# A change to a kernel

A Trainium2 kernel in raw Bass. Each change is traced through the code before it is run; then its result is given, and at the end why.

## The inputs

The reference program's inputs, by name, type and shape:

~~~text
x: float32 [4096, 512]
adj: int32 [4096, 4096]
L0_gnn_Wq: float32 [512, 512]
L0_gnn_bq: float32 [512]
L0_gnn_Wk: float32 [512, 512]
L0_gnn_bk: float32 [512]
L0_gnn_Wv: float32 [512, 512]
L0_gnn_bv: float32 [512]
L0_gnn_Wo: float32 [512, 512]
L0_gnn_bo: float32 [512]
L0_gnn_W1: float32 [2048, 512]
L0_gnn_b1: float32 [2048]
L0_gnn_W2: float32 [512, 2048]
L0_gnn_b2: float32 [512]
L0_gnn_ln1_g: float32 [512]
L0_gnn_ln1_b: float32 [512]
L0_gnn_ln2_g: float32 [512]
L0_gnn_ln2_b: float32 [512]
~~~

## The kernel

This version passes the check below. Parts that the changes do not touch are left out, as marked.

~~~python
import numpy as np
import concourse.bass as bass
from concourse import mybir
from contextlib import ExitStack
F32 = mybir.dt.float32
I32 = mybir.dt.int32
U32 = mybir.dt.uint32
ALU = mybir.AluOpType
ACT = mybir.ActivationFunctionType
AX = mybir.AxisListType
P = 128
N = 4096
D = 512
H = 8
DK = D // H
F = 2048
EPS = 1e-5
SCALE = DK ** -0.5
CD = D // P
CF = F // P
T = N // P
G = 512
NG = N // G
TG = G // P
CK = 4
KEYS = CK * P
MASKED = -8e9
RESET = 1e30
ITEMS = T * (N // KEYS)
TAB_KV, TAB_ADJ, TAB_REL, TAB_ROW, TAB_KEEP, TAB_RST, TAB = 0, 4, 8, 12, 13, 14, 16
def project_qkv(nc, xT, wT, b_q, b_k, b_v, q_tab, kv_tab):
    with ExitStack() as ctx:
        sb = lambda name, shape, dt=F32: ctx.enter_context(nc.sbuf_tensor(f"qkv_{name}", shape, dt))
        sem = lambda name: ctx.enter_context(nc.semaphore(f"qkv_{name}"))
        w = [sb(f"w_{n}", [P, CD, D]) for n in "qkv"]
        bq = sb("bq", [P, CD])
        bkv = sb("bkv", [P, 2, D])
        x = [sb(f"x_{b}", [P, CD, G]) for b in range(2)]
        q = [sb(f"q_{b}", [P, TG, CD, P]) for b in range(2)]
        kv = [sb(f"kv_{b}", [P, TG, 2, D]) for b in range(2)]
        q_ps = ctx.enter_context(nc.psum_tensor("qkv_q_ps", [P, 4, G], F32))
        kv_ps = ctx.enter_context(nc.psum_tensor("qkv_kv_ps", [P, 4, D], F32))
        w_in = sem("w_in")
        x_in = [sem(f"x_in_{b}") for b in range(2)]
        q_out = [sem(f"q_out_{b}") for b in range(2)]
        kv_out = [sem(f"kv_out_{b}") for b in range(2)]
        q_sum, q_done = sem("q_sum"), sem("q_done")
        kv_sum, kv_done = sem("kv_sum"), sem("kv_done")
        block = ctx.enter_context(nc.Block())
        @block.sync
        def _(sp):
            for n in range(3):
                sp.dma_start(w[n][:, :, :], wT[n].rearrange("(c p) o -> p c o", p=P)).then_inc(w_in, 16)
            sp.dma_start(bq[:, :], b_q).then_inc(w_in, 16)
            for n, b in enumerate((b_k, b_v)):
                sp.dma_start(bkv[:, n, :], b.rearrange("(a o) -> a o", a=1).broadcast_to([P, D])).then_inc(w_in, 16)
            def load(g, b):
                sp.dma_start(x[b][:, :, :], xT[:, bass.ds(g * G, G)].rearrange("(c p) n -> p c n", p=P)).then_inc(x_in[b], 16)
            def store(g, b):
                sp.wait_ge(q_done, (g + 1) * CD)
                sp.dma_start(q_tab[bass.ds(g * G, G), :].rearrange("(t p) f -> p t f", p=P),
                             q[b][:, :, :, :].rearrange("p t c q -> p t (c q)")).then_inc(q_out[b], 16)
                sp.wait_ge(kv_done, (g + 1) * 2 * TG)
                sp.dma_start(kv_tab[bass.ds(g * G, G), :].rearrange("(t p) f -> p t f", p=P),
                             kv[b][:, :, :, :].rearrange("p t c q -> p t (c q)")).then_inc(kv_out[b], 16)
            load(0, 0)
            load(1, 1)
            with sp.Fori(0, NG // 2 - 1) as pair:
                g2 = pair * 2
                for b in range(2):
                    store(g2 + b, b)
                    load(g2 + b + 2, b)
            for b in range(2):
                store(NG - 2 + b, b)
            for b in range(2):
                sp.wait_ge(q_out[b], 16 * NG // 2)
                sp.wait_ge(kv_out[b], 16 * NG // 2)
        @block.tensor
        def _(pe):
            pe.wait_ge(w_in, 16 * 6)
            def group(g, b, half):
                pe.wait_ge(x_in[b], half)
                for c in range(CD):
                    if not (isinstance(g, int) and g == 0):
                        pe.wait_ge(q_done, g * CD + c - 3)
                    for i in range(CD):
                        mm = pe.matmul(q_ps[:, c, :], w[0][:, i, c * P:(c + 1) * P], x[b][:, i, :],
                                       start=i == 0, stop=i == CD - 1)
                    mm.then_inc(q_sum, 1)
                for t in range(TG):
                    for n in range(2):
                        at = 2 * t + n
                        if at >= 4 or not (isinstance(g, int) and g == 0):
                            pe.wait_ge(kv_done, g * 2 * TG + at - 3)
                        for i in range(CD):
                            mm = pe.matmul(kv_ps[:, at % 4, :], x[b][:, i, t * P:(t + 1) * P], w[1 + n][:, i, :],
                                           start=i == 0, stop=i == CD - 1)
                        mm.then_inc(kv_sum, 1)
            for b in range(2):
                group(b, b, 16)
            with pe.Fori(1, NG // 2) as pair:
                g2 = pair * 2
                for b in range(2):
                    group(g2 + b, b, g2 * 8 + 16)
        @block.scalar
        def _(act):
            act.wait_ge(w_in, 16 * 6)
            def group(g, b, stored):
                if stored is not None:
                    act.wait_ge(q_out[b], stored)
                for c in range(CD):
                    act.wait_ge(q_sum, g * CD + c + 1)
                    act.activation(q[b][:, :, c, :], q_ps[:, c, :].rearrange("p (t q) -> p t q", q=P),
                                   ACT.Identity, bias=bq[:, c:c + 1]).then_inc(q_done, 1)
            for b in range(2):
                group(b, b, None)
            with act.Fori(1, NG // 2) as pair:
                g2 = pair * 2
                for b in range(2):
                    group(g2 + b, b, g2 * 8)
        @block.vector
        def _(dve):
            dve.wait_ge(w_in, 16 * 6)
            def group(g, b, stored):
                if stored is not None:
                    dve.wait_ge(kv_out[b], stored)
                for at in range(2 * TG):
                    dve.wait_ge(kv_sum, g * 2 * TG + at + 1)
                    dve.tensor_tensor(kv[b][:, at // 2, at % 2, :], kv_ps[:, at % 4, :], bkv[:, at % 2, :],
                                      ALU.add).then_inc(kv_done, 1)
            for b in range(2):
                group(b, b, None)
            with dve.Fori(1, NG // 2) as pair:
                g2 = pair * 2
                for b in range(2):
                    group(g2 + b, b, g2 * 8)
def attend(nc, tab, adj_tab, q_tab, kv_tab, ctx_out, ident_in, iota_in, items):
    with ExitStack() as ctx:
        sb = lambda name, shape, dt=F32: ctx.enter_context(nc.sbuf_tensor(f"att_{name}", shape, dt))
        two = lambda name, shape, dt=F32: [sb(f"{name}_{b}", shape, dt) for b in range(2)]
        ps = lambda name, shape: ctx.enter_context(nc.psum_tensor(f"att_{name}", shape, F32))
        sem = lambda name: ctx.enter_context(nc.semaphore(f"att_{name}"))
        ident = sb("ident", [P, P])
        iota = sb("iota", [P, P])
        item = two("item", [P, TAB], I32)
        kv = two("kv", [P, CK, 2 * D])
        adj = two("adj", [P, CK, P], I32)
        qT = two("qT", [P, CD, P])
        maskT = two("maskT", [P, CK, P])
        mask = two("mask", [P, KEYS])
        kT = two("kT", [P, CD, KEYS])
        s = two("s", [P, H, KEYS])
        NPT = 3
        pT = sb("pT", [P, NPT, CK, P])
        gmax = two("gmax", [P, H])
        mold = sb("mold", [P, H])
        mrun = sb("mrun", [P, H])
# ... lines 158 to 167 left out
        pT_ps = ps("pT_ps", [P, 2, KEYS])
        o_ps = ps("o_ps", [P, 2, D])
        const_in = sem("const_in")
        item_in = [sem(f"item_in_{b}") for b in range(2)]
        kv_in = [sem(f"kv_in_{b}") for b in range(2)]
        adj_in = [sem(f"adj_in_{b}") for b in range(2)]
        q_in = [sem(f"q_in_{b}") for b in range(2)]
        ctx_stored = sem("ctx_stored")
        maskT_done = sem("maskT_done")
        tr_done = sem("tr_done")
        tr_read = sem("tr_read")
        s_done = sem("s_done")
        s_read = sem("s_read")
        stat_done = sem("stat_done")
# ... lines 182 to 185 left out
        pv_done = sem("pv_done")
        o_done = sem("o_done")
        c_done = sem("c_done")
        init = sem("init")
        chain = sem("chain")
        block = ctx.enter_context(nc.Block())
        def known(i, least):
            return isinstance(i, int) and i < least
        def uses(i, b):
            return 16 * (i // 2 + 1) if isinstance(i, int) else (i - b) * 8 + 16
        @block.sync
        def _(sp):
            sp.dma_start(ident[:, :], ident_in).then_inc(const_in, 16)
            sp.dma_start(iota[:, :], iota_in).then_inc(const_in, 16)
            def load(i, b):
                if not known(i, 2):
                    sp.wait_ge(c_done, i - 1)
                    sp.wait_ge(ctx_stored, (i - 1) * 16)
                sp.dma_start(item[b][:, :], tab[bass.ds(i * P, P), :]).then_inc(item_in[b], 16)
            for b in range(2):
                load(b, b)
            with sp.Fori(0, items // 2) as pair:
                i2 = pair * 2
                for b in range(2):
                    load(i2 + b + 2, b)
        @block.gpsimd
        def _(pool):
            def gather(out, src, b, col):
                return pool.indirect_dma_start(out=out, out_offset=None, in_=src,
                                               in_offset=bass.IndirectOffsetOnAxis(ap=item[b][:, col:col + 1].bitcast(U32), axis=0))
            def load(i, b):
                pool.wait_ge(item_in[b], uses(i, b))
                if not known(i, 2):
                    pool.wait_ge(maskT_done, i - 1)
                for c in range(CK):
                    gather(adj[b][:, c, :], adj_tab, b, TAB_ADJ + c).then_inc(adj_in[b], 16)
                if not known(i, 2):
                    pool.wait_ge(s_done, (i - 1) * H)
                gather(qT[b][:, :, :].rearrange("p c q -> p (c q)"), q_tab, b, TAB_ROW).then_inc(q_in[b], 16)
                if not known(i, 2):
                    pool.wait_ge(pv_done, (i - 1) * H)
                for c in range(CK):
                    gather(kv[b][:, c, :], kv_tab, b, TAB_KV + c).then_inc(kv_in[b], 16)
            def store(i, b):
                pool.wait_ge(c_done, i + 1)
                pool.indirect_dma_start(out=ctx_out, out_offset=bass.IndirectOffsetOnAxis(ap=item[b][:, TAB_ROW:TAB_ROW + 1].bitcast(U32), axis=0),
                                        in_=cout[b][:, :], in_offset=None).then_inc(ctx_stored, 16)
                pool.wait_ge(ctx_stored, (i + 1) * 16)
            for b in range(2):
                load(b, b)
            with pool.Fori(0, items // 2) as pair:
                i2 = pair * 2
                for b in range(2):
                    store(i2 + b, b)
                    load(i2 + b + 2, b)
        @block.tensor
        def _(pe):
            pe.wait_ge(const_in, 32)
            def tr(a, b, n):
                at = a * 5 + n
                if n == 0:
                    pe.wait_ge(maskT_done, a + 1)
                if n == 1:
                    pe.wait_ge(kv_in[b], CK * uses(a, b))
                if not (isinstance(at, int) and at < 2):
                    pe.wait_ge(tr_read, at - 1)
                bank = (b + n) % 2
                for c in range(CK):
                    src = maskT[b][:, c, :] if n == 0 else kv[b][:, c, (n - 1) * P:n * P]
                    mm = pe.transpose(tr_ps[:, bank, c * P:(c + 1) * P], src, ident[:, :])
                mm.then_inc(tr_done, 1)
            def scores(a, b, h):
                if h == 0:
                    pe.wait_ge(q_in[b], uses(a, b))
                if h % 2 == 0:
                    pe.wait_ge(tr_read, a * 5 + h // 2 + 2)
                at = a * H + h
                if not (isinstance(at, int) and at < 2):
                    pe.wait_ge(s_read, at - 1)
                r = (h % 2) * DK
                pe.matmul(s_ps[:, h % 2, :], qT[b][r:r + DK, h // 2, :], kT[b][r:r + DK, h // 2, :],
                          start=True, stop=True).then_inc(s_done, 1)
            def probT(i, b, h):
                at = i * H + h
# ... lines 270 to 274 left out
                mm.then_inc(pT_done, 1)
            def values(i, b, h, slot):
                pe.wait_ge(pT_read, i * H + h + 1)
                if h == 0 and not known(i, 2):
                    pe.wait_ge(o_done, i - 1)
                for c in range(CK):
                    mm = pe.matmul(o_ps[:, b, h * DK:(h + 1) * DK], pT[:, slot, c, :],
                                   kv[b][:, c, D + h * DK:D + (h + 1) * DK], start=c == 0, stop=c == CK - 1)
                mm.then_inc(pv_done, 1)
            def step(i, b):
                for n in range(H + 2):
                    if n < 5:
                        tr(i + 1, 1 - b, n)
                    if n < H:
                        probT(i, b, n)
                    if 1 <= n <= H:
                        values(i, b, n - 1, (n - 1) % 2)
                    if n >= 2:
                        scores(i + 1, 1 - b, n - 2)
# ... lines 294 to 304 left out
        def _(act):
            def tr(a, b, n):
                act.wait_ge(tr_done, a * 5 + n + 1)
                if n == 0 and not known(a, 2):
                    act.wait_ge(s_read, (a - 1) * H)
                if n == 1 and not known(a, 2):
                    act.wait_ge(s_done, (a - 1) * H)
                out = mask[b][:, :] if n == 0 else kT[b][:, n - 1, :]
                act.activation(out, tr_ps[:, (b + n) % 2, :], ACT.Copy).then_inc(tr_read, 1)
            def alphas(a, b, half):
                hs = slice(4 * half, 4 * half + 4)
                act.wait_ge(stat_done, 2 * a + half + 1)
                if half == 0 and not known(a, 2):
                    act.wait_ge(o_done, a - 1)
                act.activation(alpha[b][:, hs], mdiff[b][:, hs], ACT.Exp, scale=SCALE).then_inc(alpha_done, 1)
            def probs(a, b, h):
                if h % 4 == 0:
                    alphas(a, b, h // 4)
                act.activation(s[b][:, h, :], s[b][:, h, :], ACT.Exp, bias=negm[b][:, h:h + 1], scale=SCALE,
                               accum_out=gsum[b][:, h:h + 1]).then_inc(p_done, 1)
            def probT(i, b, h, slot):
                at = i * H + h
                act.wait_ge(pT_done, at + 1)
                if not (isinstance(at, int) and at < 2):
                    act.wait_ge(pv_done, at - 1)
                act.activation(pT[:, slot, :, :].rearrange("p c q -> p (c q)"), pT_ps[:, h % 2, :], ACT.Copy)\
                   .then_inc(pT_read, 1)
            def step(i, b):
                for n in range(H + 2):
                    if n < 4:
                        probs(i, b, 4 + n)
                    if n < 5:
                        tr(i + 1, 1 - b, n)
                    if n < H:
                        probT(i, b, n, n % 2)
                    if n >= 6:
                        probs(i + 1, 1 - b, n - 6)
            for n in range(5):
                tr(0, 0, n)
            for h in range(4):
                probs(0, 0, h)
            for b in range(2):
                step(b, b)
            with act.Fori(1, items // 2) as pair:
                i2 = pair * 2
                for b in range(2):
                    step(i2 + b, b)
        @block.vector
        def _(dve):
            dve.memset(mrun[:, :], 0.0).then_inc(init, 1)
            dve.memset(lrun[:, :], 0.0).then_inc(init, 1)
            dve.memset(orun[:, :, :], 0.0).then_inc(init, 1)
            dve.wait_ge(init, 3)
            dve.wait_ge(const_in, 32)
            STAT, MASKS, MERGE = 4, 5, 6
            LINKS = 2 * STAT + MASKS + MERGE
            def link(ins, at):
                ins.then_inc(chain, 1)
                dve.wait_ge(chain, at)
            def masks(a, b, at):
                dve.wait_ge(adj_in[b], CK * uses(a, b))
                if not known(a, 2):
                    dve.wait_ge(tr_done, (a - 2) * 5 + 1)
                for c in range(CK):
                    dve.scalar_tensor_tensor(maskT[b][:, c, :], iota[:, :], item[b][:, TAB_REL + c:TAB_REL + c + 1].bitcast(F32),
                                             adj[b][:, c, :], op0=ALU.is_equal, op1=ALU.add).then_inc(chain, 1)
                dve.wait_ge(chain, at + CK)
                dve.tensor_scalar(maskT[b][:, :, :], maskT[b][:, :, :], 0.0, MASKED, op0=ALU.is_equal, op1=ALU.mult)\
                   .then_inc(maskT_done, 1)
                dve.wait_ge(maskT_done, a + 1)
            def scores(a, b, h):
                if h == 0:
                    dve.wait_ge(tr_read, a * 5 + 1)
                    if not known(a, 2):
                        dve.wait_ge(pT_done, (a - 1) * H)
                dve.wait_ge(s_done, a * H + h + 1)
                dve.tensor_tensor_reduce(out=s[b][:, h, :], in0=s_ps[:, h % 2, :], in1=mask[b][:, :], scale=1.0,
                                         scalar=-3e38, op0=ALU.add, op1=ALU.max,
                                         accum_out=gmax[b][:, h:h + 1]).then_inc(s_read, 1)
            def stats(a, b, half, at):
                hs = slice(4 * half, 4 * half + 4)
                dve.wait_ge(s_read, a * H + 4 * half + 4)
                if half == 0 and not known(a, 2):
                    dve.wait_ge(p_done, (a - 1) * H)
                link(dve.tensor_scalar(mold[:, hs], mrun[:, hs], item[b][:, TAB_KEEP:TAB_KEEP + 1].bitcast(F32),
                                       item[b][:, TAB_RST:TAB_RST + 1].bitcast(F32), op0=ALU.mult, op1=ALU.add), at + 1)
                link(dve.tensor_tensor(mrun[:, hs], mold[:, hs], gmax[b][:, hs], ALU.max), at + 2)
                link(dve.tensor_tensor(mdiff[b][:, hs], mold[:, hs], mrun[:, hs], ALU.subtract), at + 3)
                link(dve.tensor_scalar(negm[b][:, hs], mrun[:, hs], -SCALE, None, op0=ALU.mult), at + 4)
                dve.sem_inc(stat_done, 1)
            def merge(i, b, at):
                dve.wait_ge(p_done, i * H + H)
                dve.wait_ge(alpha_done, 2 * i + 2)
                link(dve.tensor_tensor(lrun[:, :], lrun[:, :], alpha[b][:, :], ALU.mult), at + 1)
                link(dve.tensor_tensor(lrun[:, :], lrun[:, :], gsum[b][:, :], ALU.add), at + 2)
                link(dve.reciprocal(rinv[:, :], lrun[:, :]), at + 3)
                link(dve.tensor_tensor(orun[:, :, :], orun[:, :, :], alpha[b][:, :].unsqueeze(2).broadcast_to([P, H, DK]),
                                       ALU.mult), at + 4)
                dve.wait_ge(pv_done, i * H + H)
                dve.tensor_tensor(orun[:, :, :], orun[:, :, :], o_ps[:, b, :].rearrange("p (h d) -> p h d", d=DK),
                                  ALU.add).then_inc(o_done, 1)
                dve.wait_ge(o_done, i + 1)
                if not known(i, 2):
                    dve.wait_ge(ctx_stored, (i - 1) * 16)
                dve.tensor_tensor(cout[b][:, :].rearrange("p (h d) -> p h d", d=DK), orun[:, :, :],
                                  rinv[:, :].unsqueeze(2).broadcast_to([P, H, DK]), ALU.mult).then_inc(c_done, 1)
                dve.wait_ge(c_done, i + 1)
            PER = 2 * STAT + CK + 4
            FIRST = 2 * CK + 2 * STAT
            def step(i, b):
                at = i * PER + FIRST
                for n in range(2, H + 2):
                    scores(i + 1, 1 - b, n - 2)
                    if n == 5:
                        stats(i + 1, 1 - b, 0, at)
                stats(i + 1, 1 - b, 1, at + STAT)
                merge(i, b, at + 2 * STAT)
                masks(i + 2, b, at + 2 * STAT + 4)
            dve.wait_ge(item_in[0], 16)
            masks(0, 0, 0)
            masks(1, 1, CK)
            for h in range(H):
# ... lines 427 to 435 left out
def feed_forward(nc, x_rows, ctx_rows, woT, w1T, w2T, b_o, b_1, b_2, g_1, be_1, g_2, be_2, ident_in, out):
    with ExitStack() as ctx:
        sb = lambda name, shape, dt=F32: ctx.enter_context(nc.sbuf_tensor(f"ff_{name}", shape, dt))
        sem = lambda name: ctx.enter_context(nc.semaphore(f"ff_{name}"))
        ident = sb("ident", [P, P])
        wo = sb("wo", [P, CD, D])
        w1 = sb("w1", [P, CD, F])
        w2 = sb("w2", [P, CF, D])
        b1 = sb("b1", [P, CF])
        BO, G1, BE1, B2, G2, BE2 = range(6)
        vec = sb("vec", [P, 6, D])
# ... lines 447 to 460 left out
        tr_ps = ctx.enter_context(nc.psum_tensor("ff_tr_ps", [P, 2, G], F32))
        row_ps = ctx.enter_context(nc.psum_tensor("ff_row_ps", [P, 4, D], F32))
        hid_ps = ctx.enter_context(nc.psum_tensor("ff_hid_ps", [P, 2, G], F32))
        w_in = sem("w_in")
        cx_in = [sem(f"cx_in_{b}") for b in range(2)]
        x_in = sem("x_in")
        tr_done, tr_read = sem("tr_done"), sem("tr_read")
        row_done, row_read = sem("row_done"), sem("row_read")
        hid_done, hid_read = sem("hid_done"), sem("hid_read")
        h1_done, ob_done = sem("h1_done"), sem("ob_done")
        var_done, root_done = sem("var_done"), sem("root_done")
        chain = sem("chain")
# ... lines 473 to 475 left out
        first = lambda g: isinstance(g, int) and g == 0
        @block.sync
        def _(sp):
            sp.dma_start(ident[:, :], ident_in).then_inc(w_in, 16)
            sp.dma_start(wo[:, :, :], woT.rearrange("(c p) o -> p c o", p=P)).then_inc(w_in, 16)
            for n, v in enumerate((b_o, g_1, be_1, b_2, g_2, be_2)):
                sp.dma_start(vec[:, n, :], v.rearrange("(a o) -> a o", a=1).broadcast_to([P, D])).then_inc(w_in, 16)
            sp.dma_start(b1[:, :], b_1).then_inc(w_in, 16)
            rows = lambda ap, g: ap[bass.ds(g * G, G), :].rearrange("(t p) f -> p t f", p=P)
            def load(g, b):
                if not (isinstance(g, int) and g < 2):
                    sp.wait_ge(tr_done, (g - 2) * 2 * CD + CD)
                sp.dma_start(cx[b][:, :, :], rows(ctx_rows, g)).then_inc(cx_in[b], 16)
            def load_x(g):
                if not first(g):
                    sp.wait_ge(h1_done, g * TG)
                sp.dma_start(xr[:, :, :], rows(x_rows, g)).then_inc(x_in, 16)
            def store(g):
                sp.wait_ge(ob_done, (g + 1) * TG)
                sp.dma_start(rows(out, g), ob[:, :, :]).then_inc(stored, 16)
            load(0, 0)
            load_x(0)
            sp.dma_start(w1[:, :, :], w1T.rearrange("(c p) o -> p c o", p=P)).then_inc(w_in, 16)
            sp.dma_start(w2[:, :, :], w2T.rearrange("(c p) o -> p c o", p=P)).then_inc(w_in, 16)
            load(1, 1)
            with sp.Fori(0, NG // 2 - 1) as pair:
                g2 = pair * 2
                for b in range(2):
                    load_x(g2 + b + 1)
                    load(g2 + b + 2, b)
                    store(g2 + b)
            load_x(NG - 1)
            store(NG - 2)
            store(NG - 1)
            sp.wait_ge(stored, 16 * NG)
        ROWS = 2 * TG
        def row_at(g, kind, t):
            if kind == 0:
                return t if first(g) else TG + (g - 1) * ROWS + t
            last = isinstance(g, int) and g == NG - 1
            return TG + g * ROWS + (0 if last else TG) + t
        @block.tensor
        def _(pe):
            pe.wait_ge(w_in, 16 * 11)
            def tr(at, src, c):
                if not (isinstance(at, int) and at < 2):
                    pe.wait_ge(tr_read, at - 1)
                for t in range(TG):
                    mm = pe.transpose(tr_ps[:, c % 2, t * P:(t + 1) * P], src[:, t, c * P:(c + 1) * P], ident[:, :])
                mm.then_inc(tr_done, 1)
            def attn_rows(g, b):
                pe.wait_ge(cx_in[b], 16 * (g // 2 + 1) if isinstance(g, int) else (g - b) * 8 + 16)
                for c in range(CD):
                    tr(g * 2 * CD + c, cx[b], c)
                pe.wait_ge(tr_read, g * 2 * CD + CD)
                for t in range(TG):
                    if not (first(g) and t < 2):
                        pe.wait_ge(row_read, row_at(g, 0, t) - 1)
                    for i in range(CD):
                        mm = pe.matmul(row_ps[:, t % 2, :], cxT[:, i, t * P:(t + 1) * P], wo[:, i, :],
                                       start=i == 0, stop=i == CD - 1)
                    mm.then_inc(row_done, 1)
            def hidden(g, b):
                for t in range(TG):
                    pe.wait_ge(h1_done, g * TG + t + 1)
                for c in range(CD):
                    tr(g * 2 * CD + CD + c, h1[b], c)
                pe.wait_ge(tr_read, (g + 1) * 2 * CD)
                for f in range(CF):
                    pe.wait_ge(hid_read, g * CF + f + 1)
                    for i in range(CD):
                        mm = pe.matmul(hid_ps[:, f % 2, :], w1[:, i, f * P:(f + 1) * P], h1T[:, i, :],
                                       start=i == 0, stop=i == CD - 1)
                    mm.then_inc(hid_done, 1)
            def out_rows(g):
                pe.wait_ge(hid_read, (g + 1) * CF + 2)
                for t in range(TG):
                    pe.wait_ge(row_read, row_at(g, 1, t) - 1)
                    for i in range(CF):
                        mm = pe.matmul(row_ps[:, 2 + t % 2, :], hid[:, i, t * P:(t + 1) * P], w2[:, i, :],
                                       start=i == 0, stop=i == CF - 1)
                    mm.then_inc(row_done, 1)
            attn_rows(0, 0)
            with pe.Fori(0, NG // 2 - 1) as pair:
                g2 = pair * 2
                for b in range(2):
                    hidden(g2 + b, b)
                    attn_rows(g2 + b + 1, 1 - b)
                    out_rows(g2 + b)
            hidden(NG - 2, 0)
            attn_rows(NG - 1, 1)
            out_rows(NG - 2)
            hidden(NG - 1, 1)
            out_rows(NG - 1)
        @block.scalar
        def _(act):
            act.wait_ge(w_in, 16 * 11)
            act.wait_ge(eps_set, 1)
            act.sem_inc(hid_read, 2)
            def tr(g, kind, out):
                for c in range(CD):
                    act.wait_ge(tr_done, g * 2 * CD + kind * CD + c + 1)
                    act.activation(out[:, c, :], tr_ps[:, c % 2, :], ACT.Copy).then_inc(tr_read, 1)
            def root(g, kind, t):
                mean_var, rstd = ((mv, rs), (mv2, rs2))[kind]
                act.wait_ge(var_done, row_at(g, kind, t) + 1)
                act.activation(rstd[:, t, :], mean_var[:, t, 1:2], ACT.Sqrt, bias=eps[:, :]).then_inc(root_done, 1)
            def attn_rows(g):
                if isinstance(g, int) and g == 1:
                    act.wait_ge(row_done, TG)
                elif not first(g):
                    act.wait_ge(row_done, TG + (g - 2) * ROWS + TG)
                tr(g, 0, cxT)
                for t in range(TG):
                    root(g, 0, t)
            def out_rows(g):
                for t in range(TG - 1):
                    root(g, 1, t)
            def hidden(g):
                if not first(g):
                    act.wait_ge(hid_done, g * CF)
                tr(g, 1, h1T)
                if not first(g):
                    root(g - 1, 1, TG - 1)
                    act.wait_ge(row_done, TG + g * ROWS)
                for f in range(CF):
                    act.wait_ge(hid_done, g * CF + f + 1)
                    act.activation(hid[:, f, :], hid_ps[:, f % 2, :], ACT.Relu, bias=b1[:, f:f + 1]).then_inc(hid_read, 1)
            attn_rows(0)
            hidden(0)
            attn_rows(1)
            out_rows(0)
            with act.Fori(1, NG - 1) as g:
                hidden(g)
                attn_rows(g + 1)
                out_rows(g)
            hidden(NG - 1)
            out_rows(NG - 1)
            root(NG - 1, 1, TG - 1)
        @block.vector
        def _(dve):
            dve.wait_ge(w_in, 16 * 11)
            dve.memset(eps[:, :], EPS).then_inc(eps_set, 1)
            def norm(at, rows, out, stat, mean_var, rstd, gain, shift, sem_done, root_at):
                def link(ins):
                    nonlocal at
                    at = at + 1
                    ins.then_inc(chain, 1)
                    dve.wait_ge(chain, at)
                link(dve.bn_stats(stat, rows))
                dve.bn_aggr(mean_var, stat).then_inc(var_done, 1)
                dve.wait_ge(root_done, root_at)
                link(dve.reciprocal(rstd, rstd))
                link(dve.tensor_scalar(rows, rows, mean_var[:, 0:1], rstd, op0=ALU.subtract, op1=ALU.mult))
                link(dve.tensor_tensor(rows, rows, vec[:, gain, :], ALU.mult))
                dve.tensor_tensor(out, rows, vec[:, shift, :], ALU.add).then_inc(sem_done, 1)
            CH1 = 6
            def chain_at(g, kind, t):
                base = row_at(g, kind, t)
                return base * CH1
            def attn_rows(g, b):
                dve.wait_ge(x_in, (g + 1) * 16)
                for t in range(TG):
                    at = chain_at(g, 0, t)
                    dve.tensor_tensor(xr[:, t, :], xr[:, t, :], vec[:, BO, :], ALU.add).then_inc(chain, 1)
                    dve.wait_ge(chain, at + 1)
                    dve.wait_ge(row_done, row_at(g, 0, t) + 1)
                    dve.tensor_tensor(xr[:, t, :], xr[:, t, :], row_ps[:, t % 2, :], ALU.add).then_inc(row_read, 1)
                    dve.wait_ge(row_read, row_at(g, 0, t) + 1)
                    if t == 0 and not (isinstance(g, int) and g < 2):
                        dve.wait_ge(tr_done, (g - 1) * 2 * CD)
                    norm(at + 1, xr[:, t, :], h1[b][:, t, :], bn[:, t, :], mv[:, t, :], rs[:, t, :], G1, BE1, h1_done, row_at(g, 0, t) + 1)
                    dve.wait_ge(h1_done, g * TG + t + 1)
                    dve.sem_inc(chain, 1)
            def out_rows(g, b):
                for t in range(TG):
                    at = chain_at(g, 1, t)
                    dve.tensor_tensor(h1[b][:, t, :], h1[b][:, t, :], vec[:, B2, :], ALU.add).then_inc(chain, 1)
                    dve.wait_ge(chain, at + 1)
                    dve.wait_ge(row_done, row_at(g, 1, t) + 1)
                    dve.tensor_tensor(h1[b][:, t, :], h1[b][:, t, :], row_ps[:, 2 + t % 2, :], ALU.add).then_inc(row_read, 1)
                    dve.wait_ge(row_read, row_at(g, 1, t) + 1)
                    if t == 0 and not first(g):
                        dve.wait_ge(stored, g * 16)
                    norm(at + 1, h1[b][:, t, :], ob[:, t, :], bn2[:, t, :], mv2[:, t, :], rs2[:, t, :], G2, BE2, ob_done, row_at(g, 1, t) + 1)
                    dve.sem_inc(chain, 1)
            attn_rows(0, 0)
            with dve.Fori(0, NG // 2 - 1) as pair:
                g2 = pair * 2
                for b in range(2):
                    attn_rows(g2 + b + 1, 1 - b)
                    out_rows(g2 + b, b)
            attn_rows(NG - 1, 1)
            out_rows(NG - 2, 0)
            out_rows(NG - 1, 1)
def layer(nc, a):
    q_tab = nc.dram_tensor("q_tab", [N, D], F32, kind="Internal").ap()
    kv_tab = nc.dram_tensor("kv_tab", [N, 2 * D], F32, kind="Internal").ap()
    ctx_rows = nc.dram_tensor("ctx_rows", [N, D], F32, kind="Internal").ap()
    project_qkv(nc, a["xT"], [a["wqT"], a["wkT"], a["wvT"]], a["bq"], a["bk"], a["bv"], q_tab, kv_tab)
    attend(nc, a["tab"], a["adj_tab"], q_tab, kv_tab, ctx_rows, a["ident"], a["iota"], ITEMS)
    feed_forward(nc, a["x"], ctx_rows, a["woT"], a["w1T"], a["w2T"], a["bo"], a["b1"], a["b2"], a["g1"], a["be1"],
                 a["g2"], a["be2"], a["ident"], a["out"])
def item_table():
    tab = np.zeros((ITEMS + 2, P, TAB), np.int32)
    real = tab.view(np.float32)
    p = np.arange(P)
    for i in range(ITEMS + 2):
        t, g = (i // (N // KEYS), i % (N // KEYS)) if i < ITEMS else (0, 0)
        for c in range(CK):
            col = g * KEYS + c * P + p
            tab[i, :, TAB_KV + c] = col
            tab[i, :, TAB_ADJ + c] = t * N + col
            real[i, :, TAB_REL + c] = col - t * P
        tab[i, :, TAB_ROW] = t * P + p
        real[i, :, TAB_KEEP] = float(g > 0)
        real[i, :, TAB_RST] = 0.0 if g else -RESET
    return tab.reshape(-1, TAB)
def kernel(**inputs):
# ... lines 695 to 708 left out
    arrays["iota"] = np.tile(np.arange(P, dtype=np.float32), (P, 1))
    arrays["tab"] = item_table()
    nc = bacc.Bacc("TRN2", target_bir_lowering=False, num_devices=1)
    args = {k: nc.dram_tensor(f"in_{k}", v.shape, _mybir.dt.from_np(v.dtype), kind="ExternalInput").ap()
            for k, v in arrays.items()}
    args["out"] = nc.dram_tensor("out_rows", [N, D], F32, kind="ExternalOutput").ap()
# ... lines 715 to 718 left out
~~~

## The check

Each version is built for the chip and then run in the instruction-level simulator with its race detector on. The run must end, and the outputs must be finite and agree with the reference within bounds. A version can fail by a data race, a semaphore race, a deadlock, NaN or inf, wrong values, a read of memory that it has not written, or a refusal by the build. The simulator fills memory that was never written with NaN and refuses most reads of bytes that still belong to an earlier tile.

## Change 1, to the kernel above

~~~diff
--- before.py
+++ after.py
@@ -27,7 +27,13 @@
 MASKED = -8e9
 RESET = 1e30
 ITEMS = T * (N // KEYS)
-TAB_KV, TAB_ADJ, TAB_REL, TAB_ROW, TAB_KEEP, TAB_RST, TAB = 0, 4, 8, 12, 13, 14, 16
+TAB_K, TAB_ADJ, TAB_REL, TAB_Q, TAB_V, TAB_KEEP, TAB_RST, TAB_OUT, TAB = 0, 4, 8, 12, 13, 17, 18, 19, 21
+AHEAD = 3
+def wait_alone(engine, met, *waits):
+    waits = [(s, v if isinstance(v, int) else engine.snap(v)) for s, v in waits]
+    engine.wait_ge(*met)
+    for semaphore, value in waits:
+        engine.wait_ge(semaphore, value)
 def project_qkv(nc, xT, wT, b_q, b_k, b_v, q_tab, kv_tab):
     with ExitStack() as ctx:
         sb = lambda name, shape, dt=F32: ctx.enter_context(nc.sbuf_tensor(f"qkv_{name}", shape, dt))
@@ -57,12 +63,13 @@
             def load(g, b):
                 sp.dma_start(x[b][:, :, :], xT[:, bass.ds(g * G, G)].rearrange("(c p) n -> p c n", p=P)).then_inc(x_in[b], 16)
             def store(g, b):
-                sp.wait_ge(q_done, (g + 1) * CD)
+                wait_alone(sp, (w_in, 16 * 6), (q_done, (g + 1) * CD))
                 sp.dma_start(q_tab[bass.ds(g * G, G), :].rearrange("(t p) f -> p t f", p=P),
                              q[b][:, :, :, :].rearrange("p t c q -> p t (c q)")).then_inc(q_out[b], 16)
-                sp.wait_ge(kv_done, (g + 1) * 2 * TG)
-                sp.dma_start(kv_tab[bass.ds(g * G, G), :].rearrange("(t p) f -> p t f", p=P),
-                             kv[b][:, :, :, :].rearrange("p t c q -> p t (c q)")).then_inc(kv_out[b], 16)
+                wait_alone(sp, (w_in, 16 * 6), (kv_done, (g + 1) * 2 * TG))
+                for n in range(2):
+                    sp.dma_start(kv_tab[n][bass.ds(g * G, G), :].rearrange("(t p) f -> p t f", p=P),
+                                 kv[b][:, :, n, :]).then_inc(kv_out[b], 16)
             load(0, 0)
             load(1, 1)
             with sp.Fori(0, NG // 2 - 1) as pair:
@@ -74,7 +81,7 @@
                 store(NG - 2 + b, b)
             for b in range(2):
                 sp.wait_ge(q_out[b], 16 * NG // 2)
-                sp.wait_ge(kv_out[b], 16 * NG // 2)
+                sp.wait_ge(kv_out[b], 16 * NG)
         @block.tensor
         def _(pe):
             pe.wait_ge(w_in, 16 * 6)
@@ -133,8 +140,8 @@
             with dve.Fori(1, NG // 2) as pair:
                 g2 = pair * 2
                 for b in range(2):
-                    group(g2 + b, b, g2 * 8)
-def attend(nc, tab, adj_tab, q_tab, kv_tab, ctx_out, ident_in, iota_in, items):
+                    group(g2 + b, b, g2 * 16)
+def attend(nc, tab, adj_tab, q_tab, k_tab, v_tab, ctx_out, ident_in, iota_in, items):
     with ExitStack() as ctx:
         sb = lambda name, shape, dt=F32: ctx.enter_context(nc.sbuf_tensor(f"att_{name}", shape, dt))
         two = lambda name, shape, dt=F32: [sb(f"{name}_{b}", shape, dt) for b in range(2)]
@@ -142,8 +149,11 @@
         sem = lambda name: ctx.enter_context(nc.semaphore(f"att_{name}"))
         ident = sb("ident", [P, P])
         iota = sb("iota", [P, P])
-        item = two("item", [P, TAB], I32)
-        kv = two("kv", [P, CK, 2 * D])
+        tab_a = two("tab_a", [P, TAB_V], I32)
+        tab_b = two("tab_b", [P, TAB_OUT - TAB_V], I32)
+        tab_c = two("tab_c", [P, 2], I32)
+        k = two("k", [P, CK, D])
+        v = two("v", [P, CK, D])
         adj = two("adj", [P, CK, P], I32)
         qT = two("qT", [P, CD, P])
         maskT = two("maskT", [P, CK, P])
@@ -168,8 +178,11 @@
         pT_ps = ps("pT_ps", [P, 2, KEYS])
         o_ps = ps("o_ps", [P, 2, D])
         const_in = sem("const_in")
-        item_in = [sem(f"item_in_{b}") for b in range(2)]
-        kv_in = [sem(f"kv_in_{b}") for b in range(2)]
+        tab_a_in = [sem(f"tab_a_in_{b}") for b in range(2)]
+        tab_b_in = [sem(f"tab_b_in_{b}") for b in range(2)]
+        tab_c_in = [sem(f"tab_c_in_{b}") for b in range(2)]
+        k_in = [sem(f"k_in_{b}") for b in range(2)]
+        v_in = [sem(f"v_in_{b}") for b in range(2)]
         adj_in = [sem(f"adj_in_{b}") for b in range(2)]
         q_in = [sem(f"q_in_{b}") for b in range(2)]
         ctx_stored = sem("ctx_stored")
@@ -197,47 +210,93 @@
         def _(sp):
             sp.dma_start(ident[:, :], ident_in).then_inc(const_in, 16)
             sp.dma_start(iota[:, :], iota_in).then_inc(const_in, 16)
-            def load(i, b):
+            def load(i, b, part, first, last, landed):
+                sp.dma_start(part[b][:, :], tab[bass.ds(i * P, P), first:last]).then_inc(landed[b], 16)
+            def load_a(i, b):
                 if not known(i, 2):
-                    sp.wait_ge(c_done, i - 1)
-                    sp.wait_ge(ctx_stored, (i - 1) * 16)
-                sp.dma_start(item[b][:, :], tab[bass.ds(i * P, P), :]).then_inc(item_in[b], 16)
-            for b in range(2):
-                load(b, b)
-            with sp.Fori(0, items // 2) as pair:
-                i2 = pair * 2
-                for b in range(2):
-                    load(i2 + b + 2, b)
+                    wait_alone(sp, (const_in, 32),
+                               (k_in[b], CK * uses(i - 2, b)),
+                               (adj_in[b], CK * uses(i - 2, b)),
+                               (q_in[b], uses(i - 2, b)),
+                               (maskT_done, i - 1))
+                load(i, b, tab_a, TAB_K, TAB_V, tab_a_in)
+            def load_b(i, b):
+                if not known(i, 2):
+                    wait_alone(sp, (const_in, 32),
+                               (v_in[b], CK * uses(i - 2, b)),
+                               (stat_done, 2 * i - 2))
+                load(i, b, tab_b, TAB_V, TAB_OUT, tab_b_in)
+            def load_c(i, b):
+                if not known(i, 2):
+                    wait_alone(sp, (const_in, 32), (ctx_stored, (i - 1) * 16))
+                load(i, b, tab_c, TAB_OUT, TAB, tab_c_in)
+            def step(i, b):
+                load_a(i + 3, 1 - b)
+                load_b(i + 2, b)
+                load_c(i + 1, 1 - b)
+            for b in range(2):
+                load_a(b, b)
+                load_b(b, b)
+            load_a(2, 0)
+            load_c(0, 0)
+            for b in range(2):
+                step(b, b)
+            with sp.Fori(1, items // 2) as pair:
+                for b in range(2):
+                    step(pair * 2 + b, b)
+            for b in range(2):
+                sp.wait_ge(tab_a_in[b], (items // 2 + 2 - b) * 16)
+                sp.wait_ge(tab_b_in[b], (items // 2 + 1) * 16)
+                sp.wait_ge(tab_c_in[b], (items // 2 + 1 - b) * 16)
         @block.gpsimd
         def _(pool):
-            def gather(out, src, b, col):
+            pool.wait_ge(const_in, 32)
+            def gather(out, src, index):
                 return pool.indirect_dma_start(out=out, out_offset=None, in_=src,
-                                               in_offset=bass.IndirectOffsetOnAxis(ap=item[b][:, col:col + 1].bitcast(U32), axis=0))
-            def load(i, b):
-                pool.wait_ge(item_in[b], uses(i, b))
-                if not known(i, 2):
-                    pool.wait_ge(maskT_done, i - 1)
+                                               in_offset=bass.IndirectOffsetOnAxis(ap=index.bitcast(U32), axis=0))
+            def load_kq(i, b):
+                used = [] if known(i, 2) else [
+                    (tr_done, (i - 1) * 5),
+                    (maskT_done, i - 1),
+                    (s_done, (i - 1) * H)]
+                wait_alone(pool, (const_in, 32), (tab_a_in[b], uses(i, b)), *used)
                 for c in range(CK):
-                    gather(adj[b][:, c, :], adj_tab, b, TAB_ADJ + c).then_inc(adj_in[b], 16)
-                if not known(i, 2):
-                    pool.wait_ge(s_done, (i - 1) * H)
-                gather(qT[b][:, :, :].rearrange("p c q -> p (c q)"), q_tab, b, TAB_ROW).then_inc(q_in[b], 16)
-                if not known(i, 2):
-                    pool.wait_ge(pv_done, (i - 1) * H)
+                    gather(adj[b][:, c, :], adj_tab, tab_a[b][:, TAB_ADJ + c:TAB_ADJ + c + 1]).then_inc(adj_in[b], 16)
                 for c in range(CK):
-                    gather(kv[b][:, c, :], kv_tab, b, TAB_KV + c).then_inc(kv_in[b], 16)
+                    gather(k[b][:, c, :], k_tab, tab_a[b][:, TAB_K + c:TAB_K + c + 1]).then_inc(k_in[b], 16)
+                gather(qT[b][:, :, :].rearrange("p c q -> p (c q)"), q_tab, tab_a[b][:, TAB_Q:TAB_Q + 1])\
+                    .then_inc(q_in[b], 16)
+            def load_v(i, b):
+                used = [] if known(i, 2) else [(pv_done, (i - 1) * H)]
+                wait_alone(pool, (const_in, 32), (tab_b_in[b], uses(i, b)), *used)
+                for c in range(CK):
+                    gather(v[b][:, c, :], v_tab, tab_b[b][:, c:c + 1]).then_inc(v_in[b], 16)
             def store(i, b):
-                pool.wait_ge(c_done, i + 1)
-                pool.indirect_dma_start(out=ctx_out, out_offset=bass.IndirectOffsetOnAxis(ap=item[b][:, TAB_ROW:TAB_ROW + 1].bitcast(U32), axis=0),
+                wait_alone(pool, (const_in, 32), (tab_c_in[b], uses(i, b)),
+                           (ctx_stored, i * 16),
+                           (c_done, i + 1))
+                pool.indirect_dma_start(out=ctx_out, out_offset=bass.IndirectOffsetOnAxis(ap=tab_c[b][:, 0:1].bitcast(U32), axis=0),
                                         in_=cout[b][:, :], in_offset=None).then_inc(ctx_stored, 16)
-                pool.wait_ge(ctx_stored, (i + 1) * 16)
-            for b in range(2):
-                load(b, b)
-            with pool.Fori(0, items // 2) as pair:
-                i2 = pair * 2
-                for b in range(2):
-                    store(i2 + b, b)
-                    load(i2 + b + 2, b)
+            def step(i, b):
+                load_kq(i + 2, b)
+                load_v(i + 1, 1 - b)
+                if not known(i, 1):
+                    store(i - 1, 1 - b)
+            for b in range(2):
+                load_kq(b, b)
+            load_v(0, 0)
+            for b in range(2):
+                step(b, b)
+            with pool.Fori(1, items // 2) as pair:
+                for b in range(2):
+                    step(pair * 2 + b, b)
+            store(items - 1, 1)
+            pool.wait_ge(ctx_stored, items * 16)
+            for b in range(2):
+                pool.wait_ge(adj_in[b], (items // 2 + 1) * CK * 16)
+                pool.wait_ge(k_in[b], (items // 2 + 1) * CK * 16)
+                pool.wait_ge(q_in[b], (items // 2 + 1) * 16)
+            pool.wait_ge(v_in[0], (items // 2 + 1) * CK * 16)
         @block.tensor
         def _(pe):
             pe.wait_ge(const_in, 32)
@@ -246,12 +305,12 @@
                 if n == 0:
                     pe.wait_ge(maskT_done, a + 1)
                 if n == 1:
-                    pe.wait_ge(kv_in[b], CK * uses(a, b))
+                    pe.wait_ge(k_in[b], CK * uses(a, b))
                 if not (isinstance(at, int) and at < 2):
                     pe.wait_ge(tr_read, at - 1)
                 bank = (b + n) % 2
                 for c in range(CK):
-                    src = maskT[b][:, c, :] if n == 0 else kv[b][:, c, (n - 1) * P:n * P]
+                    src = maskT[b][:, c, :] if n == 0 else k[b][:, c, (n - 1) * P:n * P]
                     mm = pe.transpose(tr_ps[:, bank, c * P:(c + 1) * P], src, ident[:, :])
                 mm.then_inc(tr_done, 1)
             def scores(a, b, h):
@@ -275,11 +334,13 @@
                 mm.then_inc(pT_done, 1)
             def values(i, b, h, slot):
                 pe.wait_ge(pT_read, i * H + h + 1)
+                if h == 0:
+                    pe.wait_ge(v_in[b], CK * uses(i, b))
                 if h == 0 and not known(i, 2):
                     pe.wait_ge(o_done, i - 1)
                 for c in range(CK):
                     mm = pe.matmul(o_ps[:, b, h * DK:(h + 1) * DK], pT[:, slot, c, :],
-                                   kv[b][:, c, D + h * DK:D + (h + 1) * DK], start=c == 0, stop=c == CK - 1)
+                                   v[b][:, c, h * DK:(h + 1) * DK], start=c == 0, stop=c == CK - 1)
                 mm.then_inc(pv_done, 1)
             def step(i, b):
                 for n in range(H + 2):
@@ -362,11 +423,12 @@
                 ins.then_inc(chain, 1)
                 dve.wait_ge(chain, at)
             def masks(a, b, at):
+                dve.wait_ge(tab_a_in[b], uses(a, b))
                 dve.wait_ge(adj_in[b], CK * uses(a, b))
                 if not known(a, 2):
                     dve.wait_ge(tr_done, (a - 2) * 5 + 1)
                 for c in range(CK):
-                    dve.scalar_tensor_tensor(maskT[b][:, c, :], iota[:, :], item[b][:, TAB_REL + c:TAB_REL + c + 1].bitcast(F32),
+                    dve.scalar_tensor_tensor(maskT[b][:, c, :], iota[:, :], tab_a[b][:, TAB_REL + c:TAB_REL + c + 1].bitcast(F32),
                                              adj[b][:, c, :], op0=ALU.is_equal, op1=ALU.add).then_inc(chain, 1)
                 dve.wait_ge(chain, at + CK)
                 dve.tensor_scalar(maskT[b][:, :, :], maskT[b][:, :, :], 0.0, MASKED, op0=ALU.is_equal, op1=ALU.mult)\
@@ -377,17 +439,19 @@
                     dve.wait_ge(tr_read, a * 5 + 1)
                     if not known(a, 2):
                         dve.wait_ge(pT_done, (a - 1) * H)
-                dve.wait_ge(s_done, a * H + h + 1)
+                wait_alone(dve, (const_in, 32), (s_done, a * H + h + 1))
                 dve.tensor_tensor_reduce(out=s[b][:, h, :], in0=s_ps[:, h % 2, :], in1=mask[b][:, :], scale=1.0,
                                          scalar=-3e38, op0=ALU.add, op1=ALU.max,
                                          accum_out=gmax[b][:, h:h + 1]).then_inc(s_read, 1)
             def stats(a, b, half, at):
                 hs = slice(4 * half, 4 * half + 4)
                 dve.wait_ge(s_read, a * H + 4 * half + 4)
+                if half == 0:
+                    dve.wait_ge(tab_b_in[b], uses(a, b))
                 if half == 0 and not known(a, 2):
                     dve.wait_ge(p_done, (a - 1) * H)
-                link(dve.tensor_scalar(mold[:, hs], mrun[:, hs], item[b][:, TAB_KEEP:TAB_KEEP + 1].bitcast(F32),
-                                       item[b][:, TAB_RST:TAB_RST + 1].bitcast(F32), op0=ALU.mult, op1=ALU.add), at + 1)
+                link(dve.tensor_scalar(mold[:, hs], mrun[:, hs], tab_b[b][:, TAB_KEEP - TAB_V:TAB_KEEP - TAB_V + 1].bitcast(F32),
+                                       tab_b[b][:, TAB_RST - TAB_V:TAB_RST - TAB_V + 1].bitcast(F32), op0=ALU.mult, op1=ALU.add), at + 1)
                 link(dve.tensor_tensor(mrun[:, hs], mold[:, hs], gmax[b][:, hs], ALU.max), at + 2)
                 link(dve.tensor_tensor(mdiff[b][:, hs], mold[:, hs], mrun[:, hs], ALU.subtract), at + 3)
                 link(dve.tensor_scalar(negm[b][:, hs], mrun[:, hs], -SCALE, None, op0=ALU.mult), at + 4)
@@ -420,7 +484,6 @@
                 stats(i + 1, 1 - b, 1, at + STAT)
                 merge(i, b, at + 2 * STAT)
                 masks(i + 2, b, at + 2 * STAT + 4)
-            dve.wait_ge(item_in[0], 16)
             masks(0, 0, 0)
             masks(1, 1, CK)
             for h in range(H):
@@ -484,14 +547,14 @@
             rows = lambda ap, g: ap[bass.ds(g * G, G), :].rearrange("(t p) f -> p t f", p=P)
             def load(g, b):
                 if not (isinstance(g, int) and g < 2):
-                    sp.wait_ge(tr_done, (g - 2) * 2 * CD + CD)
+                    wait_alone(sp, (w_in, 16 * 11), (tr_done, (g - 2) * 2 * CD + CD))
                 sp.dma_start(cx[b][:, :, :], rows(ctx_rows, g)).then_inc(cx_in[b], 16)
             def load_x(g):
                 if not first(g):
-                    sp.wait_ge(h1_done, g * TG)
+                    wait_alone(sp, (w_in, 16 * 11), (h1_done, g * TG))
                 sp.dma_start(xr[:, :, :], rows(x_rows, g)).then_inc(x_in, 16)
             def store(g):
-                sp.wait_ge(ob_done, (g + 1) * TG)
+                wait_alone(sp, (w_in, 16 * 11), (ob_done, (g + 1) * TG))
                 sp.dma_start(rows(out, g), ob[:, :, :]).then_inc(stored, 16)
             load(0, 0)
             load_x(0)
@@ -622,7 +685,9 @@
                     at = at + 1
                     ins.then_inc(chain, 1)
                     dve.wait_ge(chain, at)
-                link(dve.bn_stats(stat, rows))
+                at = at + 1
+                dve.bn_stats(stat, rows).then_inc(chain, 1)
+                wait_alone(dve, (w_in, 16 * 11), (chain, at))
                 dve.bn_aggr(mean_var, stat).then_inc(var_done, 1)
                 dve.wait_ge(root_done, root_at)
                 link(dve.reciprocal(rstd, rstd))
@@ -670,24 +735,25 @@
             out_rows(NG - 1, 1)
 def layer(nc, a):
     q_tab = nc.dram_tensor("q_tab", [N, D], F32, kind="Internal").ap()
-    kv_tab = nc.dram_tensor("kv_tab", [N, 2 * D], F32, kind="Internal").ap()
+    k_tab = nc.dram_tensor("k_tab", [N, D], F32, kind="Internal").ap()
+    v_tab = nc.dram_tensor("v_tab", [N, D], F32, kind="Internal").ap()
     ctx_rows = nc.dram_tensor("ctx_rows", [N, D], F32, kind="Internal").ap()
-    project_qkv(nc, a["xT"], [a["wqT"], a["wkT"], a["wvT"]], a["bq"], a["bk"], a["bv"], q_tab, kv_tab)
-    attend(nc, a["tab"], a["adj_tab"], q_tab, kv_tab, ctx_rows, a["ident"], a["iota"], ITEMS)
+    project_qkv(nc, a["xT"], [a["wqT"], a["wkT"], a["wvT"]], a["bq"], a["bk"], a["bv"], q_tab, [k_tab, v_tab])
+    attend(nc, a["tab"], a["adj_tab"], q_tab, k_tab, v_tab, ctx_rows, a["ident"], a["iota"], ITEMS)
     feed_forward(nc, a["x"], ctx_rows, a["woT"], a["w1T"], a["w2T"], a["bo"], a["b1"], a["b2"], a["g1"], a["be1"],
                  a["g2"], a["be2"], a["ident"], a["out"])
 def item_table():
-    tab = np.zeros((ITEMS + 2, P, TAB), np.int32)
+    tab = np.zeros((ITEMS + AHEAD, P, TAB), np.int32)
     real = tab.view(np.float32)
     p = np.arange(P)
-    for i in range(ITEMS + 2):
+    for i in range(ITEMS + AHEAD):
         t, g = (i // (N // KEYS), i % (N // KEYS)) if i < ITEMS else (0, 0)
         for c in range(CK):
             col = g * KEYS + c * P + p
-            tab[i, :, TAB_KV + c] = col
+            tab[i, :, TAB_K + c] = tab[i, :, TAB_V + c] = col
             tab[i, :, TAB_ADJ + c] = t * N + col
             real[i, :, TAB_REL + c] = col - t * P
-        tab[i, :, TAB_ROW] = t * P + p
+        tab[i, :, TAB_Q] = tab[i, :, TAB_OUT] = t * P + p
         real[i, :, TAB_KEEP] = float(g > 0)
         real[i, :, TAB_RST] = 0.0 if g else -RESET
     return tab.reshape(-1, TAB)
~~~

### Trace

1. The hunks in order.
- Constants: nine table names with `TAB = 21`, `AHEAD = 3`, helper `wait_alone`.
- `project_qkv` SP `store`: q_done and kv_done waits go through `wait_alone`; the kv store becomes two DMAs on `kv_out[b]`; end wait 16*NG; DVE wait `g2 * 16`.
- `attend` buffers: `item` becomes `tab_a`, `tab_b`, `tab_c`; `kv` becomes `k` and `v`; semaphores split likewise.
- SP and Pool streams of `attend` rewritten.
- PE: `k_in`, `v_in`, reads of `k` and `v`. DVE: `tab_a_in`, `tab_b_in`, new operands; `item_in[0]` wait removed.
- `feed_forward`: SP waits and the wait after `bn_stats` go through `wait_alone`.
- `layer` and `item_table`: two DRAM tables, three extra items.

2. Does `wait_alone` change which value is waited for? It snaps every non-int value, waits on `met`, then issues each `wait_ge`. The values are computed from loop counters, so the early snap cannot go stale. `met` must be reachable: in `project_qkv` SP issues 3 + 1 + 2 = 6 weight DMAs before any store, so w_in 96 arrives. In `feed_forward` the count is ident, wo, six vectors, b1, w1, w2 = 11; the calls before w1 and w2 are `load(0, 0)` and `load_x(0)`, which skip the wait. `const_in` 32 comes from two DMAs at the head of SP. No cycle arises here.

3. kv_out counts. Each group adds 32 to `kv_out[b]`. DVE group 2 reuses buffer 0 and waits 2*16 = 32; group 3 also 32 on `kv_out[1]`; group 6 waits 96 = three groups. End: four groups of 32 = 128 = 16*8. Contents: `at % 2 == 0` uses w[1], so slice n=0 is K and goes to `kv_tab[0]` = `k_tab`; n=1 goes to `v_tab`. Source and destination are both [P, TG, D]. Both tables are complete before SP leaves the block.

4. Table layout. Nine names, nine values. `tab_a` takes columns 0..12: K 0–3, ADJ 4–7, REL 8–11, Q 12. `tab_b` takes 13..18: V at local 0–3, KEEP at 4, RST at 5, matching `TAB_KEEP - TAB_V`. `tab_c` takes 19..20, index at local 0. `item_table` fills TAB_Q and TAB_OUT with t*P+p, and K and V with col. Column 20 is zero and unused. The two pointer scalars in `stats` are both bitcast to F32, and all the moved operands remain SBUF operands of their old dtypes.

5. Which rows does SP read? `load_a` covers 0..258: the prologue 0, 1, 2 and then i+3 for i to 255. The table has 256+3 items, so 258 is its last. `load_b` covers 0..257, `load_c` 0..256. End waits: tab_a even items 130, odd 129 against `items // 2 + 2 - b` = 130, 129; tab_b 129 each; tab_c 129 and 128. All equal.

6. `uses` with symbolic items. Step i=2, b=0: `load_a(5, 1)` waits `uses(3, 1)` = (3-1)*8+16 = 32, two uses. Step 3: `load_a(6, 0)` waits `uses(4, 0)` = 48, three uses. k_in and adj_in multiply by 4, matching four gathers of 16. Prologue `load_a(2, 0)` waits `k_in[0]` 64, adj_in 64, q_in 16, maskT_done 1, all from item 0, whose tables were loaded first.

7. Can a table be overwritten under a reader? `tab_a` of item i waits for all three gather kinds of i-2 and for maskT_done i-1, so masks(i-2), the REL reader, is over. `tab_b` waits `v_in` of i-2 and stat_done 2i-2, which counts both halves through i-2; each `sem_inc(stat_done, 1)` follows a completed chain wait. `tab_c` waits ctx_stored (i-1)*16, so store i-2, which read its offsets, has landed. Closed.

8. Can a gather overwrite data in use? `load_kq(i)`: tr_done (i-1)*5 covers transposes of k through i-2; maskT_done i-1 covers adj; s_done (i-1)*H covers qT. `load_v(i)`: pv_done (i-1)*H covers values through i-2. The old pv_done guard on K is no longer needed because V is now a separate buffer. `cout[b]` is still protected by the ctx_stored (i-1)*16 wait in `merge`.

9. Can different increments meet one wait? The Trainium skill's DMA page warns that two DMAs in flight on one semaphore can fill a partial count. Here PE waits for all 4*16 of an item, and the next item on the buffer is gathered only after that item's consumers finished. For SP's wait on `k_in` of i-2, the gathers of i need tab_a of i, which SP issues afterwards. `v_in` has the same shape through tab_b. ctx_stored is serial: `store(i)` waits `(ctx_stored, i * 16)` before issuing; for i=0 that is a wait for 0, satisfied trivially. kv_out's two DMAs are awaited as 32.

10. Do the streams wait in a circle? Take a middle step i. Pool `load_kq(i+2)` needs tab_a(i+2), issued in SP step i-1 after maskT_done i+1, i.e. masks(i), issued in DVE step i-2. It also needs s_done (i+1)*H: PE step i-1, which needs v_in(i-1), issued in Pool step i-2. `load_v(i+1)` needs pv_done i*H, from PE step i-1, and tab_b(i+1), from SP step i-1. `store(i-1)` needs c_done i from DVE step i-1, whose `stats(i)` needs tab_b(i), from SP step i-2, and whose merge needs ctx_stored (i-2)*16, from Pool step i-2.
SP step i: `load_a(i+3)` needs masks(i+1), DVE step i-1, whose adj comes from Pool step i-1; `load_b(i+2)` needs stats(i), DVE step i-1, and v_in(i), Pool step i-1; `load_c(i+1)` needs store(i-1), Pool step i, whose own inputs SP issued by step i-1. Every edge goes back or ends in a stream already past it.

11. First trips. Pool: `load_kq(0)`, `load_kq(1)`, `load_v(0)`, then step 0: `load_kq(2)` waits tr_done 5, maskT_done 1, s_done 8, item 0 work that needs no V. `load_v(1)` is unguarded, as buffer 1 is fresh; `known(0, 1)` skips the store. Step 1 issues `load_kq(3)`, waiting tr_done 10 and s_done 16: PE step 0, with v_in(0) already issued. SP reaches `load_c(0)` after `load_a(2)`, which needs only gathers and masks of item 0. The trip starts.

12. Last trips. Pool ends with `load_kq(257)`, `load_v(256)`, `store(254)` and then `store(255)`, tab_c(255) coming from SP step 254. k_in, adj_in and q_in see 129 items per buffer, as waited; `v_in[0]` 129 items; `v_in[1]`'s last, 255, is awaited by PE. SP step 255: `load_a(258)` needs gathers of 256 and maskT_done 257; `load_b(257)` needs stat_done 512; `load_c(256)` needs ctx_stored 255*16. All are reached by step-255 work.

13. First reads under new names. `masks` waits `tab_a_in[b]` ahead of REL, which replaces the removed `item_in[0]` wait. `stats` waits `tab_b_in[b]` at half 0; half 1 follows on the same engine. `values` waits `v_in[b]` at h == 0. In `norm`, `at` is incremented once and bn_stats adds one to `chain`, the same count as `link`. The tables' data in SBUF grows by 2*(21-16)*4 = 40 bytes a partition, since k plus v equals the old kv. A few semaphores are added.

14. The left-out parts (`kernel`, probT and some declarations among them) are not touched by the change. The riskiest new access is the K gather running ahead of the V reads; `(tr_done, (i - 1) * 5)` orders it. Next is the reload of `tab_b`, closed by stat_done and v_in. No fault was found; the remaining risk is register use by the many snaps. The forecast is a pass.

Verdict before the run: it passes the check (chance of passing: 85 in 100).

### Result

The version passed the check.

## Why change 1 passed

A near version failed with a semaphore race:

~~~text
SemaphoreRace: SP (I-5010) waits for semaphore $100 qkv_w_in >= 96, which can be met by SP (I-52) (incremented it to 96) and also by SP (I-57) (incremented it to 576): on hardware the wait may pass after either.
~~~

From that version to this one (the hunks that bear on the fault; 8 others are left out):

~~~diff
--- before.py
+++ after.py
@@ -55,15 +57,15 @@
         def _(sp):
             for n in range(3):
-                sp.dma_start(w[n][:, :, :], wT[n].rearrange("(c p) o -> p c o", p=P)).then_inc(w_in, 16 * 6)
-            sp.dma_start(bq[:, :], b_q).then_inc(w_in, 16 * 6)
+                sp.dma_start(w[n][:, :, :], wT[n].rearrange("(c p) o -> p c o", p=P)).then_inc(w_in, 16)
+            sp.dma_start(bq[:, :], b_q).then_inc(w_in, 16)
             for n, b in enumerate((b_k, b_v)):
-                sp.dma_start(bkv[:, n, :], b.rearrange("(a o) -> a o", a=1).broadcast_to([P, D])).then_inc(w_in, 16 * 6)
+                sp.dma_start(bkv[:, n, :], b.rearrange("(a o) -> a o", a=1).broadcast_to([P, D])).then_inc(w_in, 16)
             def load(g, b):
                 sp.dma_start(x[b][:, :, :], xT[:, bass.ds(g * G, G)].rearrange("(c p) n -> p c n", p=P)).then_inc(x_in[b], 16)
             def store(g, b):
-                wait_alone(sp, (w_in, 16 * 6), q_done, (g + 1) * CD)
+                wait_alone(sp, (w_in, 16 * 6), (q_done, (g + 1) * CD))
                 sp.dma_start(q_tab[bass.ds(g * G, G), :].rearrange("(t p) f -> p t f", p=P),
                              q[b][:, :, :, :].rearrange("p t c q -> p t (c q)")).then_inc(q_out[b], 16)
-                wait_alone(sp, (w_in, 16 * 6), kv_done, (g + 1) * 2 * TG)
+                wait_alone(sp, (w_in, 16 * 6), (kv_done, (g + 1) * 2 * TG))
                 for n in range(2):
                     sp.dma_start(kv_tab[n][bass.ds(g * G, G), :].rearrange("(t p) f -> p t f", p=P),
@@ -530,25 +540,25 @@
         @block.sync
         def _(sp):
-            sp.dma_start(ident[:, :], ident_in).then_inc(w_in, 16 * 11)
-            sp.dma_start(wo[:, :, :], woT.rearrange("(c p) o -> p c o", p=P)).then_inc(w_in, 16 * 11)
+            sp.dma_start(ident[:, :], ident_in).then_inc(w_in, 16)
+            sp.dma_start(wo[:, :, :], woT.rearrange("(c p) o -> p c o", p=P)).then_inc(w_in, 16)
             for n, v in enumerate((b_o, g_1, be_1, b_2, g_2, be_2)):
-                sp.dma_start(vec[:, n, :], v.rearrange("(a o) -> a o", a=1).broadcast_to([P, D])).then_inc(w_in, 16 * 11)
-            sp.dma_start(b1[:, :], b_1).then_inc(w_in, 16 * 11)
+                sp.dma_start(vec[:, n, :], v.rearrange("(a o) -> a o", a=1).broadcast_to([P, D])).then_inc(w_in, 16)
+            sp.dma_start(b1[:, :], b_1).then_inc(w_in, 16)
             rows = lambda ap, g: ap[bass.ds(g * G, G), :].rearrange("(t p) f -> p t f", p=P)
             def load(g, b):
                 if not (isinstance(g, int) and g < 2):
-                    wait_alone(sp, (w_in, 16 * 11), tr_done, (g - 2) * 2 * CD + CD)
+                    wait_alone(sp, (w_in, 16 * 11), (tr_done, (g - 2) * 2 * CD + CD))
                 sp.dma_start(cx[b][:, :, :], rows(ctx_rows, g)).then_inc(cx_in[b], 16)
             def load_x(g):
                 if not first(g):
-                    wait_alone(sp, (w_in, 16 * 11), h1_done, g * TG)
+                    wait_alone(sp, (w_in, 16 * 11), (h1_done, g * TG))
                 sp.dma_start(xr[:, :, :], rows(x_rows, g)).then_inc(x_in, 16)
             def store(g):
-                wait_alone(sp, (w_in, 16 * 11), ob_done, (g + 1) * TG)
+                wait_alone(sp, (w_in, 16 * 11), (ob_done, (g + 1) * TG))
                 sp.dma_start(rows(out, g), ob[:, :, :]).then_inc(stored, 16)
             load(0, 0)
             load_x(0)
-            sp.dma_start(w1[:, :, :], w1T.rearrange("(c p) o -> p c o", p=P)).then_inc(w_in, 16 * 11)
-            sp.dma_start(w2[:, :, :], w2T.rearrange("(c p) o -> p c o", p=P)).then_inc(w_in, 16 * 11)
+            sp.dma_start(w1[:, :, :], w1T.rearrange("(c p) o -> p c o", p=P)).then_inc(w_in, 16)
+            sp.dma_start(w2[:, :, :], w2T.rearrange("(c p) o -> p c o", p=P)).then_inc(w_in, 16)
             load(1, 1)
             with sp.Fori(0, NG // 2 - 1) as pair:
~~~

The easiest place to break is the new wait `wait_alone(sp, (w_in, 16 * 6), (q_done, (g + 1) * CD))`, placed in a store that SP repeats. It is safe only if 96 on `w_in` has one meaning.

Here each of the six loads (three weights, `bq`, two into `bkv`) ends in `.then_inc(w_in, 16)`. The total is 6 × 16 = 96, so nothing short of all six meets the wait.

The near version gave each of the six `16 * 6`. One load then reaches 96 and all six reach 576. The message reports exactly that: SP (I-5010) waits for `qkv_w_in >= 96`, which I-52 can meet at 96 and I-57 at 576. The race rule comes from the message. That DMAs finish independently, so an intermediate count does not tell which bytes landed, is the DMA page's.

By the code, `pe.wait_ge(w_in, 16 * 6)` could likewise pass after a single load, with other weights still absent; its effect on values was not run. `feed_forward` had the same pattern, eleven loads of `16 * 11`; here they add 16 each, 176 in all. The message names only the `qkv` one. The passing kernel before the change already had `.then_inc(w_in, 16)`. The near diff changes other lines too; whether any of them would have failed alone was not run.

The trace in hindsight. The forecast was right. Step 2 came nearest to the deciding point, counting six and eleven loads, but used the counts only for reachability: "`w_in` 96 arrives". Step 9, on increments that can meet one wait, passes over `w_in`. The key fact, that 96 is reached only by all six, is left implicit. Step 14 names the K gather as riskiest, a place the near message does not touch.

The recounts hold: tab_a 130 and 129, tab_b 129 each, tab_c 129 and 128, `v_in[0]` 129 items. Step 11 leans on the left-out PE prologue for the first scores. The result settles the doubt over snap registers for this build and simulator; it shows nothing about the chip.

To carry over. When a wait on a load semaphore is added or repeated, check that the threshold equals the sum of all increments that can have been issued to it by then, leaving out those ordered after the wait or after the increments that it counts, so that no part of the loads can reach it, and not only that it is reachable.
